# A change to a kernel

A Trainium2 kernel in Tile. Each change is traced through the code before it is run; then its result is given, and at the end why.

## The inputs

From the reference program:

~~~python
kernel_name = 'mk_cond_seq_d2_seqx_r2_cb07d2'
~~~

The reference program's inputs, by name, type and shape:

~~~text
x: float32 [32, 128, 512]
cond_2048: float32 [32, 1024]
mask_BxS_ik0: int32 [32, 128]
mask_BxSx1_fk1: float32 [32, 128, 1]
L0_cond_norm_scale: float32 [512]
L0_cond_norm_bias: float32 [512]
L0_cond_Wq: float32 [512, 512]
L0_cond_bq: float32 [512]
L0_cond_Wk: float32 [512, 512]
L0_cond_bk: float32 [512]
L0_cond_Wv: float32 [512, 512]
L0_cond_bv: float32 [512]
L0_cond_film_emb_W: float32 [1024, 1024]
L0_cond_film_emb_b: float32 [1024]
L0_cond_film_norm_scale: float32 [512]
L0_cond_film_norm_bias: float32 [512]
L0_cond_film_out_W: float32 [512, 512]
L0_cond_film_out_b: float32 [512]
L1_cond_ln_w: float32 [512]
L1_cond_ln_b: float32 [512]
L1_cond_Wq: float32 [512, 512]
L1_cond_bq: float32 [512]
L1_cond_Wk: float32 [512, 512]
L1_cond_bk: float32 [512]
L1_cond_Wv: float32 [512, 512]
L1_cond_bv: float32 [512]
L1_cond_W_emb: float32 [1024, 1024]
L1_cond_b_emb: float32 [1024]
L1_cond_ln2_w: float32 [512]
L1_cond_ln2_b: float32 [512]
L1_cond_W_out: float32 [512, 512]
L1_cond_b_out: float32 [512]
~~~

## The kernel

This version passes the check below.

~~~python
import bisect
from contextlib import ExitStack
import concourse.bass as bass
import concourse.tile as tile
from concourse import mybir
from concourse.masks import make_identity
from concourse._compat import with_exitstack
F32 = mybir.dt.float32
I32 = mybir.dt.int32
AF = mybir.ActivationFunctionType
ALU = mybir.AluOpType
AX = mybir.AxisListType
PSUM = bass.MemoryType.PSUM
P = 128
B, T, D, E = 32, 128, 512, 1024
NC = D // P
NE = E // P
G = 2
GT = G * T
HEADS = (16, 8)
EPS = 1e-5
NEG = -3.0e38
C_LNS, C_LNB, C_BK, C_FNS, C_FNB, C_FB = 0, 4, 8, 12, 16, 20
NCOL = 28
class Buf:
    def __init__(self, kind, name):
        self.kind, self.name = kind, name
        self.ap = None
        self.left = 0
        self.free_at = 0.0
        self.writers, self.readers = {}, {}
class Kind:
    def __init__(self, pool, tag, shape, bufs, dtype=F32, queue=True):
        self.pool, self.tag, self.shape, self.bufs, self.dtype = pool, tag, shape, bufs, dtype
        self.queue = queue
        self.made, self.given = [], 0
        self.live = 0
        self.freed = [0.0] * bufs
    def new(self, name):
        b = Buf(self, f"{self.tag}_{name}")
        self.made.append(b)
        return b
class Op:
    __slots__ = ("eng", "occ", "lat", "fn", "need", "users", "wait", "ready", "due", "bufs", "lock", "table", "n", "at")
class Plan:
    HOP = {"PE": 0.17, "DVE": 0.07, "ACT": 0.07, "POOL": 0.07, "SP": 0.07}
    SAFE = {"PE": 0.0, "DVE": 0.1, "ACT": 0.1, "POOL": 0.1, "SP": 2.0}
    TAIL = {"PE": 0.13, "DVE": 0.08, "ACT": 0.12, "POOL": 0.01, "SP": 0.0}
    def __init__(self, nc):
        self.nc = nc
        self.ops = []
        self.base = 0.0
    def op(self, eng, occ, fn, reads=(), writes=(), tail=None, due=0.0, lock=False, table=None):
        o = Op()
        if tail is None:
            tail = self.TAIL[eng]
        o.eng, o.occ, o.lat, o.fn, o.lock, o.table = eng, occ, occ + tail, fn, lock, table
        o.users, o.ready, o.n, o.at = [], 0.0, len(self.ops), 0.0
        o.due = self.base + due
        need, bufs = set(), []
        for x, w in [(x, False) for x in reads] + [(x, True) for x in writes]:
            b, part = x if isinstance(x, tuple) else (x, None)
            if not isinstance(b, Buf):
                continue
            if b not in bufs:
                bufs.append(b)
            parts = set(b.writers) | set(b.readers) if part is None else {part, None}
            for p in parts:
                if p in b.writers:
                    need.add(b.writers[p])
                if w:
                    need.update(b.readers.get(p, ()))
            if w:
                if part is None:
                    b.writers, b.readers = {}, {}
                b.writers[part] = o
                b.readers[part] = []
            else:
                b.readers.setdefault(part, []).append(o)
        need.discard(o)
        o.need, o.wait, o.bufs = need, len(need), bufs
        for d in need:
            d.users.append(o)
        for b in bufs:
            b.left += 1
        self.ops.append(o)
        return o
    def schedule(self):
        free, held, lock_free, dma_free, table = {}, {}, {"DVE": 0.0, "POOL": 0.0}, 0.0, None
        ready = {}
        for o in self.ops:
            if not o.wait:
                ready.setdefault(o.eng, []).append(o)
        done = []
        while any(ready.values()):
            best = None
            for eng, waiting in ready.items():
                f = free.get(eng, 0.0)
                first, able = None, []
                for o in waiting:
                    at = max(f, o.ready)
                    ok = True
                    for b in o.bufs:
                        if b.ap is None and b.kind is not None and not getattr(b, "placed", False):
                            k = b.kind
                            if k.live >= k.bufs or (k.queue and k.made[k.given] is not b):
                                ok = False
                                break
                            at = max(at, k.freed[0])
                    if not ok:
                        continue
                    if o.lock:
                        at = max(at, lock_free["POOL" if eng == "DVE" else "DVE"])
                    able.append((at, o))
                    first = at if first is None else min(first, at)
                if first is None:
                    continue
                slack = 0.25 if eng == "PE" else 0.1
                at, o = min((x for x in able if x[0] <= first + slack), key=lambda x: (x[1].due, x[1].n))
                if best is None or at < best[0]:
                    best = at, o
            if best is None:
                raise RuntimeError("no place for any tile")
            at, o = best
            occ, lat = o.occ, o.lat
            if o.eng == "ACT" and o.table and o.table != table:
                occ, lat, table = occ + 1.3, lat + 1.3, o.table
            if o.eng == "SP":
                begin = max(at + occ, dma_free)
                dma_free = begin + o.lat
                end, free["SP"] = dma_free + 1.95, at + o.occ
            else:
                end, free[o.eng] = at + lat, at + occ
            if o.lock:
                lock_free[o.eng] = at + occ
            o.at = at
            ready[o.eng].remove(o)
            done.append(o)
            for b in o.bufs:
                if not getattr(b, "placed", False):
                    b.placed = True
                    if b.kind is not None:
                        k = b.kind
                        k.live += 1
                        k.freed.pop(0)
                        if k.queue:
                            k.given += 1
                b.left -= 1
                b.free_at = max(b.free_at, end)
                if not b.left and b.kind is not None:
                    b.kind.live -= 1
                    bisect.insort(b.kind.freed, b.free_at + self.HOP["DVE"])
            for u in o.users:
                u.wait -= 1
                u.ready = max(u.ready, end + (self.HOP[u.eng] + self.SAFE[o.eng] if u.eng != o.eng else 0.0))
                if not u.wait:
                    ready.setdefault(u.eng, []).append(u)
        if len(done) != len(self.ops):
            raise RuntimeError("operations left over")
        return done
    def emit(self):
        for o in self.schedule():
            for b in o.bufs:
                if b.ap is None:
                    k = b.kind
                    b.ap = k.pool.tile(k.shape, k.dtype, tag=k.tag, name=b.name, bufs=k.bufs)
            o.fn()
PACKED = (0.75, 1.12)
def mm(n, cols, transpose=False):
    return n * (0.109 if transpose else 2 * max(0.112, cols / 1200 + 0.003))
def dve(n):
    return 0.074 + n / 970
def act(n, pointers=0, psum=True):
    return (0.05 if psum else 0.093) + 0.093 * pointers + n / 1200
def pool(n, both=True):
    return 0.16 + n / 480 if both else n / 512
@with_exitstack
def two_linear_attention_layers(
    ctx: ExitStack,
    tc: tile.TileContext,
    x: bass.AP,
    condT: bass.AP,
    mask0: bass.AP,
    mask0T: bass.AP,
    mask1: bass.AP,
    mask1T: bass.AP,
    cols: bass.AP,
    rows: bass.AP,
    Wk0: bass.AP,
    Wq0: bass.AP,
    Wv0: bass.AP,
    Wo0: bass.AP,
    We0: bass.AP,
    Wk1: bass.AP,
    Wq1: bass.AP,
    Wv1: bass.AP,
    Wo1: bass.AP,
    We1: bass.AP,
    out: bass.AP,
):
    nc = tc.nc
    sb = ctx.enter_context(tc.tile_pool(name="sb", bufs=1))
    dr = ctx.enter_context(tc.tile_pool(name="dr", bufs=B, space=bass.MemoryType.DRAM))
    ps = ctx.enter_context(tc.tile_pool(name="ps", bufs=8, space=PSUM))
    plan = Plan(nc)
    op = plan.op
    def fixed(tag, shape, dtype=F32):
        return Kind(sb, tag, shape, 1, dtype).new("c")
    def kind(tag, shape, bufs, dtype=F32):
        return Kind(sb, tag, shape, bufs, dtype)
    bank = Kind(ps, "bank", [P, 512], 8, queue=False)
    def load(dst, src, nbytes, reads=(), part=None, due=0.0):
        def go():
            nc.sync.dma_start(out=dst.ap if part is None else part(dst.ap), in_=src)
        op("SP", 0.43, go, reads, [dst], tail=nbytes / 330e3 - 0.43, due=due)
    ident = fixed("ident", [P, P])
    fold = fixed("fold", [P, B])
    mhalf = fixed("mhalf", [P, G])
    atts = [fixed(f"att{i}", [P, G, NC, P]) for i in range(2)]
    op("POOL", 0.6, lambda: make_identity(nc, ident.ap), (), [ident])
    op("POOL", 0.2, lambda: nc.gpsimd.memset(mhalf.ap, -0.5), (), [mhalf])
    def make_fold():
        for j in range(P // B):
            nc.vector.tensor_copy(fold.ap[j * B : (j + 1) * B, :], ident.ap[j * B : (j + 1) * B, j * B : (j + 1) * B])
    op("DVE", 0.5, make_fold, [ident], [fold])
    for t in atts:
        op("POOL", 2.3, lambda t=t: nc.gpsimd.memset(t.ap, 0.0), (), [t], due=20)
    cols_sb = fixed("cols", [P, 2 * NCOL])
    nanf = fixed("nanf", [P, B])
    cT = fixed("cT", [P, NE, B])
    m0T = fixed("m0T", [P, B], I32)
    keep = [fixed("keep0", [P, B]), fixed("keep1", [P, B])]
    k_rows = kind("rows", [P, 3, D], 2)
    k_w = {
        "k": kind("wk", [P, 7, 2, D // 2], 1),
        "qv": kind("wqv", [P, 7, 2, D], 1),
        "o": kind("wo", [P, 7, 2, D // 2], 1),
    }
    W, R = {}, {}
    src = {
        ("k", 0): (Wk0,), ("qv", 0): (Wq0, Wv0), ("o", 0): (Wo0,),
        ("k", 1): (Wk1,), ("qv", 1): (Wq1, Wv1), ("o", 1): (Wo1,),
    }
    def load_w(w, L, due):
        t = W[w, L] = k_w[w].new(str(L))
        for kh in range(2):
            for nh in range(2):
                i = 2 * kh + nh
                s = src[w, L][nh if w == "qv" else 0].rearrange("(h c p) n -> h p c n", h=2, p=P)[kh]
                if w != "qv":
                    s = s[:, :, nh * (D // 2) : (nh + 1) * (D // 2)]
                op("SP", 0.43, lambda t=t, i=i, s=s: nc.sync.dma_start(out=t.ap[:, i], in_=s), (), [(t, i)],
                   tail=(1.6 if w == "qv" else 0.8) - 0.43, due=due)
    def sum_w(w, L, due):
        t, n = W[w, L], 2 * D if w == "qv" else D
        for i, x, y in ((5, 3, 1), (1, 1, 0), (4, 3, 1), (6, 2, 4)):
            op("DVE", dve(n), lambda i=i, x=x, y=y: nc.vector.tensor_tensor(t.ap[:, i], t.ap[:, x], t.ap[:, y], ALU.subtract),
               [(t, x), (t, y)], [(t, i)], due=due, lock=True)
    def load_rows(L, due):
        t = R[L] = k_rows.new(str(L))
        load(t, rows[3 * L : 3 * L + 3].partition_broadcast(P), 3 << 18, due=due)
    def col(L, c):
        return cols_sb.ap[:, L * NCOL + c : L * NCOL + c + 1]
    def colb(L, c, n):
        return cols_sb.ap[:, L * NCOL + c : L * NCOL + c + n].unsqueeze(2).to_broadcast([P, n, B])
    k_mb = kind("mb", [P, GT], 2)
    k_mi = kind("mi", [P, GT], 2, I32)
    k_x = kind("x", [P, G, D], 4)
    xs = {}
    k_x1 = Kind(dr, "x1", [T, D], B)
    x1 = [k_x1.new(str(b)) for b in range(B)]
    def load_x(j, L, due):
        t = xs[j, L] = k_x.new(f"{j}_{L}")
        for b in range(G):
            s = x1[j * G + b]
            op("SP", 0.43, lambda b=b, s=s: nc.sync.dma_start(out=t.ap[:, b, :], in_=s.ap if L else x[j * G + b]),
               [s] if L else (), [(t, b)], tail=0.37, due=due)
    plan.base = -1000.0
    load_x(0, 0, 0)
    masks = {}
    def load_mask(j, L, due):
        t = masks[j, L] = (k_mb if L else k_mi).new(f"{j}_{L}")
        src = (mask1 if L else mask0)[j * G : (j + 1) * G]
        load(t, src.rearrange("b t -> (b t)").partition_broadcast(P), 1 << 17, due=due)
    load(cols_sb, cols, 1 << 15, due=1)
    load_w("k", 0, 1)
    load_mask(0, 0, 3)
    load_rows(0, 4)
    load_w("qv", 0, 5)
    load_x(1, 0, 7)
    load_mask(1, 0, 7)
    load(cT, condT.rearrange("(c p) b -> p c b", p=P), 1 << 17, due=8)
    load(m0T, mask0T, 1 << 14, due=8)
    load(keep[1], mask1T, 1 << 14, due=8)
    op("DVE", 0.6, lambda: nc.vector.tensor_scalar(keep[0].ap, m0T.ap, 1.0, None, ALU.not_equal), [m0T], [keep[0]])
    fa = [fixed(f"fa{L}", [P, NC, B]) for L in range(2)]
    fc = [fixed(f"fc{L}", [P, NC, B]) for L in range(2)]
    k_we = kind("we", [P, 4, D], 1)
    k_y = kind("y", [P, G, D], 2)
    k_ss = kind("ss", [P, NE, B], 1)
    def film(L, We):
        e = [bank.new(f"em{L}_{h}") for h in range(2)]
        for h in range(2):
            for half in range(2):
                w = k_we.new(f"{L}_{h}_{half}")
                load(w, We[half * 4 * P : (half + 1) * 4 * P, h * D : (h + 1) * D].rearrange("(c p) n -> p c n", p=P), 1 << 20, due=10 + 2 * h + half)
                def go(h=h, half=half, w=w):
                    for j in range(4):
                        nc.tensor.matmul(
                            e[h].ap[j * B : (j + 1) * B, :],
                            cT.ap[:, 4 * half + j, :],
                            w.ap[:, j, :],
                            start=(half == 0),
                            stop=(half == 1),
                            tile_position=(0, j * B),
                        )
                op("PE", mm(1, 512) + 0.095, go, [cT, w], [e[h]], due=12 + 2 * h + half)
        esb = k_y.new(f"e{L}")
        for h in range(2):
            op("ACT", act(512), lambda h=h: nc.scalar.copy(esb.ap[:, h, :], e[h].ap), [e[h]], [(esb, h)], due=14)
        tp = bank.new(f"etp{L}")
        def total():
            for c in range(NE):
                nc.tensor.matmul(
                    tp.ap[:, c * B : (c + 1) * B], esb.ap[:, c // NC, c % NC * P : (c % NC + 1) * P], fold.ap, start=True, stop=True
                )
        op("PE", mm(NE, B), total, [esb, fold], [tp], due=15)
        ss = k_ss.new(str(L))
        sc, sh = (lambda: ss.ap[:, 0:NC, :]), (lambda: ss.ap[:, NC:NE, :])
        def rest():
            t = tp.ap[:, : NE * B].rearrange("p (c b) -> p c b", b=B)
            nc.vector.tensor_tensor(ss.ap, t, colb(L, C_FB, NE), ALU.add)
        op("DVE", dve(256), rest, [tp, cols_sb], [ss], due=16)
        op("DVE", dve(128), lambda: nc.vector.tensor_scalar(sc(), sc(), 1.0, None, ALU.add), [ss], [ss], due=16)
        op("DVE", dve(128), lambda: nc.vector.tensor_tensor(fa[L].ap, sc(), colb(L, C_FNS, NC), ALU.mult), [ss, cols_sb], [fa[L]], due=16)
        op("DVE", dve(128), lambda: nc.vector.tensor_tensor(fc[L].ap, sc(), colb(L, C_FNB, NC), ALU.mult), [ss, cols_sb], [fc[L]], due=16)
        op("DVE", dve(128), lambda: nc.vector.tensor_tensor(fc[L].ap, fc[L].ap, sh(), ALU.add), [ss, fc[L]], [fc[L]], due=16)
    op("ACT", act(256), lambda: nc.scalar.activation(cT.ap, cT.ap, AF.Silu), [cT], [cT], table="silu", due=9)
    film(0, We0)
    load_w("o", 0, 18)
    plan.base = -900.0
    film(1, We1)
    k_some = kind("some", [P, G], 3)
    k_norm = {
        s: (kind("st" + s, [P, G, 6], 3), kind("mv" + s, [P, G, 2], 3), kind("rstd" + s, [P, G], 3))
        for s in "ab"
    }
    k_z = kind("z", [P, G, D], 2)
    k_xnT = kind("xnT", [P, NC, GT], 2)
    k_S = {s: kind("S" + s, [P, 4, 2, T], 2) for s in "xh"}
    k_kT = kind("kT", [P, NC, G, T], 2)
    k_km = kind("kmax", [P, NC, G], 3)
    k_ks = kind("ksum", [P, NC, G], 3)
    k_q = kind("q", [P, D], 4)
    k_v = kind("v", [P, D], 4)
    k_qm = kind("qmax", [P, 16], 4)
    k_rq = kind("rq", [P, 16], 4)
    k_qb = kind("qb", [P, 4, G, NC, 32], 2)
    k_qT = kind("qT", [P, G, NC, T], 2)
    k_k = kind("k", [P, D], 2)
    k_hT = kind("hT", [P, NC, GT], 2)
    def sums(s, a, n, due, key):
        S = k_S[s].new(n)
        A = lambda i, h: (lambda: a.ap[:, 2 * h : 2 * h + 2, i * T : (i + 1) * T])
        A11, A12, A21, A22 = A(0, 0), A(0, 1), A(1, 0), A(1, 1)
        at = lambda i: (lambda: S.ap[:, i])
        a11, a12, a21, a22 = ([(a, key(c, i)) for c in (2 * h, 2 * h + 1)] for i in range(G) for h in range(2))
        for i, x, y, f, r in (
            (2, A11, A21, ALU.subtract, a11 + a21),
            (0, A21, A22, ALU.add, a21 + a22),
            (1, at(0), A11, ALU.subtract, a11 + [(S, 0)]),
            (3, A12, at(1), ALU.subtract, a12 + [(S, 1)]),
        ):
            op("POOL", pool(2 * T), lambda i=i, x=x, y=y, f=f: nc.gpsimd.tensor_tensor(S.ap[:, i], x(), y(), f), r, [(S, i)], due=due, lock=True)
        return {
            1: (A11, a11, 0), 2: (A12, a12, 2), 3: (at(3), [(S, 3)], 3), 4: (A22, a22, 6),
            5: (at(0), [(S, 0)], 1), 6: (at(1), [(S, 1)], 4), 7: (at(2), [(S, 2)], 5),
        }
    def norm(srcb, s, n, due, apart):
        st, mv, rstd = (k.new(n) for k in k_norm[s])
        for b in range(G):
            op("DVE", dve(512), lambda b=b: nc.vector.bn_stats(st.ap[:, b, :], srcb.ap[:, b, :]), [(srcb, b)], [(st, b)], due=due)
            op("DVE", 0.1, lambda b=b: nc.vector.bn_aggr(mv.ap[:, b, :], st.ap[:, b, :]), [(st, b)], [(mv, b)], due=due)
        for b in [slice(0, 1), slice(1, 2)] if apart else [slice(0, G)]:
            key = [(rstd, i) for i in range(G)[b]]
            op("DVE", 0.075, lambda b=b: nc.vector.tensor_scalar(rstd.ap[:, b], mv.ap[:, b, 1], EPS, None, ALU.add), [(mv, i) for _, i in key], key, due=due)
            op("POOL", 0.65, lambda b=b: nc.gpsimd.tensor_tensor(rstd.ap[:, b], rstd.ap[:, b], mhalf.ap[:, b], ALU.pow), [mhalf], key, due=due)
        return mv, rstd
    def job(j, L, far, edge, plain):
        n = f"{j}_{L}"
        H = HEADS[L]
        dh = D // H
        b0 = j * G
        xg = xs[j, L]
        rows_sb = R[L]
        row = lambda i: rows_sb.ap[:, i, :]
        if (j, L) not in masks:
            load_mask(j, L, -30)
        if L == 0:
            mi, mb, some = masks[j, L], k_mb.new(n), k_some.new(n)
            op("DVE", 0.25, lambda: nc.vector.tensor_scalar(mb.ap, mi.ap, 1.0, NEG, ALU.is_equal, ALU.mult), [mi], [mb], due=0, lock=True)
            op("DVE", dve(256), lambda: nc.vector.tensor_reduce(some.ap, mb.ap.rearrange("p (b t) -> p b t", b=G), AX.X, ALU.max), [mb], [some], due=0)
            op("DVE", 0.1, lambda: nc.vector.tensor_scalar(some.ap, some.ap, 0.5 * NEG, None, ALU.is_ge), [some], [some], due=10)
            op("DVE", 0.12, lambda: nc.vector.reciprocal(some.ap, some.ap), [some], [some], due=10)
            op("DVE", 0.1, lambda: nc.vector.tensor_scalar(nanf.ap[:, b0 : b0 + G], some.ap, 0.0, None, ALU.mult), [some], [(nanf, j)], due=10)
        else:
            mb = masks[j, L]
            op("DVE", 0.25, lambda: nc.vector.tensor_scalar(mb.ap, mb.ap, 1.0, 1.0e6, ALU.subtract, ALU.mult), [mb], [mb], due=0, lock=True)
        mv, rstd = norm(xg, "a", n, -24, edge)
        z = k_z.new(n)
        for b in range(G):
            op("DVE", 0.46, lambda b=b: nc.vector.tensor_scalar(
                z.ap[:, b, :], xg.ap[:, b, :], mv.ap[:, b, 0:1], rstd.ap[:, b : b + 1], ALU.subtract, ALU.mult),
                [(xg, b), (mv, b), (rstd, b)], [(z, b)], due=-22, lock=True)
            if L == 0:
                op("POOL", pool(512), lambda b=b: nc.gpsimd.tensor_tensor(xg.ap[:, b, :], xg.ap[:, b, :], row(2), ALU.add),
                   [rows_sb], [(xg, b)], due=20, lock=True)
            else:
                op("DVE", 0.663, lambda b=b: nc.vector.scalar_tensor_tensor(
                    xg.ap[:, b, :], xg.ap[:, b, :], nanf.ap[:, b0 + b : b0 + b + 1], row(2), ALU.add, ALU.add),
                   [rows_sb, (nanf, j)], [(xg, b)], due=20, lock=True)
        xnT = k_xnT.new(n)
        for c2 in range(NC // 2):
            tp = bank.new(f"xtp{n}_{c2}")
            def go(c2=c2, tp=tp):
                for i in range(2):
                    c = 2 * c2 + i
                    for b in range(G):
                        nc.tensor.transpose(tp.ap[:, (i * G + b) * T : (i * G + b + 1) * T], z.ap[:, b, c * P : (c + 1) * P], ident.ap)
            op("PE", mm(4, P, True), go, [z, ident], [tp], due=-21)
            for i in range(2):
                c = 2 * c2 + i
                op("ACT", act(GT, 2), lambda c=c, i=i, tp=tp: nc.scalar.activation(
                    xnT.ap[:, c, :], tp.ap[:, i * GT : (i + 1) * GT], AF.Identity, bias=col(L, C_LNB + c), scale=col(L, C_LNS + c)),
                    [tp, cols_sb], [(xnT, c)], due=-21)
        left = None if plain else sums("x", xnT, n, -20, lambda c, i: c)
        kT, km, ks = k_kT.new(n), k_km.new(n), k_ks.new(n)
        kw = W["k", L]
        Ak, Bk, Ck, Ek = (bank.new(f"k{c}{n}") for c in "abce")
        def kprod(i, t, first=True, due=5):
            a, made, quarter = left[i]
            def go():
                for m in range(2):
                    for c in range(2):
                        nc.tensor.matmul(t.ap[:, m * T : (m + 1) * T], kw.ap[:, quarter, c, m * P : (m + 1) * P], a()[:, c, :],
                                         start=(first and m == 0 and c == 0), stop=(c == 1), skip_group_check=True)
            op("PE", mm(4, T), go, made + [(kw, quarter)], [t], due=due)
        def kcopy(i, h, due=5):
            for m in range(2):
                op("ACT", act(T, 1), lambda m=m: nc.scalar.activation(
                    kT.ap[:, 2 * h + m, i, :], Ak.ap[:, m * T : (m + 1) * T], AF.Identity, bias=col(L, C_BK + 2 * h + m)),
                    [Ak, cols_sb], [(kT, (i, h, m))], due=due)
        def kadd(i, h, t, due=6):
            op("DVE", dve(GT), lambda: nc.vector.tensor_tensor(
                kT.ap[:, 2 * h : 2 * h + 2, i, :], kT.ap[:, 2 * h : 2 * h + 2, i, :], t.ap[:, :GT].rearrange("p (m t) -> p m t", m=2), ALU.add),
                [t], [(kT, (i, h, m)) for m in range(2)], due=due)
        if plain:
            for m in range(NC):
                kp = bank.new(f"kp{m}{n}")
                def go(m=m, kp=kp):
                    for c in range(NC):
                        nc.tensor.matmul(kp.ap[:, :GT], kw.ap[:, 2 * (c // 2) + m // 2, c % 2, m % 2 * P : (m % 2 + 1) * P], xnT.ap[:, c, :],
                                         start=(c == 0), stop=(c == NC - 1))
                op("PE", mm(4, GT), go, [xnT, (kw, m // 2), (kw, 2 + m // 2)], [kp], due=5)
                op("ACT", act(GT, 1), lambda m=m, kp=kp: nc.scalar.activation(
                    kT.ap[:, m], kp.ap[:, :GT].rearrange("p (b t) -> p b t", b=G), AF.Identity, bias=col(L, C_BK + m)),
                    [kp, cols_sb], [(kT, (b, m // 2, m % 2)) for b in range(G)], due=5)
        else:
            kprod(1, Ak)
            kcopy(0, 0)
            kprod(2, Bk)
            kadd(0, 0, Bk)
            kprod(6, Ak, False)
            kcopy(0, 1)
            kprod(4, Ck)
            kprod(7, Ak, False)
            kcopy(1, 1)
            kcopy(1, 0)
            kprod(5, Ek)
            kadd(1, 1, Ek)
            kadd(1, 0, Ck)
            kprod(3, Ek, False)
            kadd(0, 1, Ek)
        for h in range(2):
            hs_ = slice(2 * h, 2 * h + 2)
            parts = [(kT, (i, h, m)) for i in range(G) for m in range(2)]
            op("POOL", pool(2 * GT), lambda hs_=hs_: nc.gpsimd.tensor_tensor(
                kT.ap[:, hs_].rearrange("p m b t -> p m (b t)"), kT.ap[:, hs_].rearrange("p m b t -> p m (b t)"),
                mb.ap.unsqueeze(1).to_broadcast([P, 2, GT]), ALU.add), [mb], parts, due=8, lock=True)
            op("DVE", dve(512), lambda hs_=hs_: nc.vector.tensor_reduce(km.ap[:, hs_], kT.ap[:, hs_], AX.X, ALU.max, negate=True),
               parts, [(km, h)], due=8)
            for m in (2 * h, 2 * h + 1):
                for b in range(G):
                    op("ACT", act(T, 1, False) + 0.093, lambda m=m, b=b: nc.scalar.activation(
                        kT.ap[:, m, b, :], kT.ap[:, m, b, :], AF.Exp, bias=km.ap[:, m, b : b + 1], accum_out=ks.ap[:, m, b : b + 1]),
                        [(km, h)], [(kT, (b, h, m - 2 * h)), (ks, h)], table="exp", due=8)
            op("DVE", 0.08, lambda hs_=hs_: nc.vector.reciprocal(ks.ap[:, hs_], ks.ap[:, hs_]), [], [(ks, h)], due=9)
            if L == 0:
                op("POOL", pool(512, False), lambda hs_=hs_: nc.gpsimd.tensor_tensor(
                    kT.ap[:, hs_].rearrange("p m b t -> p (m b) t"), kT.ap[:, hs_].rearrange("p m b t -> p (m b) t"),
                    ks.ap[:, hs_].rearrange("p m b -> p (m b)").unsqueeze(2).to_broadcast([P, 2 * G, T]), ALU.mult),
                    [(ks, h)], parts, due=9, lock=True)
        nbs = [f"{n}_{b}" for b in range(G)]
        qs, vs = [k_q.new(x) for x in nbs], [k_v.new(x) for x in nbs]
        qms, rqs = [k_qm.new(x) for x in nbs], [k_rq.new(x) for x in nbs]
        wqv = W["qv", L]
        Aq, Bq, Cq, Eq = (bank.new(f"q{c}{n}") for c in "abce")
        def qprod(i, t, first=True, due=11):
            a, made, quarter = left[i]
            def go():
                for c in range(2):
                    nc.tensor.matmul(t.ap, a()[:, c, :], wqv.ap[:, quarter, c, :], start=(first and c == 0), stop=(c == 1), skip_group_check=not first)
            op("PE", mm(2, 512), go, made + [(wqv, quarter)], [t], due=due)
        def qcopy(dst, i, due):
            op("DVE", dve(512), lambda: nc.vector.tensor_tensor(dst.ap, Aq.ap, row(i), ALU.add), [Aq, rows_sb], [dst], due=due)
        def qadd(dst, t, due):
            op("DVE", dve(512), lambda: nc.vector.tensor_tensor(dst.ap, dst.ap, t.ap, ALU.add), [t], [dst], due=due)
        if plain:
            for b in range(G):
                for h, dst in enumerate((qs[b], vs[b])):
                    qp = bank.new(f"qp{b}{h}{n}")
                    def go(b=b, h=h, qp=qp):
                        for c in range(NC):
                            nc.tensor.matmul(qp.ap, xnT.ap[:, c, b * T : (b + 1) * T], wqv.ap[:, 2 * (c // 2) + h, c % 2, :],
                                             start=(c == 0), stop=(c == NC - 1))
                    op("PE", mm(4, 512), go, [xnT, (wqv, h), (wqv, 2 + h)], [qp], due=11 + 4 * h + 2 * b)
                    op("DVE", dve(512), lambda h=h, dst=dst, qp=qp: nc.vector.tensor_tensor(dst.ap, qp.ap, row(h), ALU.add),
                       [qp, rows_sb], [dst], due=13 + 4 * h + 2 * b)
        else:
            qprod(1, Aq, due=11)
            qcopy(qs[0], 0, 12)
            qprod(2, Bq, due=13)
            qadd(qs[0], Bq, 14)
            qprod(6, Aq, False, 15)
            qcopy(vs[0], 1, 16)
            qprod(4, Cq, due=17)
            qprod(7, Aq, False, 18)
            qcopy(vs[1], 1, 19)
            qcopy(qs[1], 0, 19)
            qadd(qs[1], Cq, 20)
            qprod(5, Eq, due=20)
            qadd(vs[1], Eq, 21)
            qprod(3, Eq, False, 22)
            qadd(vs[0], Eq, 23)
        for b in range(G):
            q, qm, rq = qs[b], qms[b], rqs[b]
            d = 16 + 6 * b
            qh = lambda q=q: q.ap.rearrange("p (h e) -> p h e", h=H)
            op("DVE", dve(512), lambda qh=qh, qm=qm: nc.vector.tensor_reduce(qm.ap[:, :H], qh(), AX.X, ALU.max), [q], [qm], due=d)
            op("POOL", pool(512, False), lambda qh=qh, qm=qm: nc.gpsimd.tensor_tensor(
                qh(), qh(), qm.ap[:, :H].unsqueeze(2).to_broadcast([P, H, dh]), ALU.subtract), [qm], [q], due=d, lock=True)
            op("ACT", act(512, 0, False), lambda q=q: nc.scalar.activation(q.ap, q.ap, AF.Exp), [], [q], table="exp", due=d)
            op("DVE", dve(512), lambda qh=qh, rq=rq: nc.vector.tensor_reduce(rq.ap[:, :H], qh(), AX.X, ALU.add), [q], [rq], due=d + 4)
            op("DVE", 0.12, lambda rq=rq: nc.vector.reciprocal(rq.ap[:, :H], rq.ap[:, :H]), [], [rq], due=d + 4)
        qT = k_qT.new(n)
        qTc = lambda b, m: qT.ap[:, b, m, :]
        if far:
            qb = k_qb.new(n)
            for b in range(G):
                op("DVE", dve(512), lambda b=b: nc.vector.transpose(
                    qb.ap[:, :, b], qs[b].ap.rearrange("t (c j f) -> t j c f", c=NC, j=4)), [qs[b]], [(qb, b)], due=20 + 5 * b)
            for i in range(4):
                for j_ in range(4):
                    op("SP", 0.655, lambda i=i, j_=j_: nc.sync.dma_start(
                        out=qT.ap[j_ * 32 : (j_ + 1) * 32, :, :, i * 32 : (i + 1) * 32], in_=qb.ap[i * 32 : (i + 1) * 32, j_]), [qb], [(qT, (i, j_))], tail=0.1 - 0.655, due=20)
        else:
            for b in range(G):
                tq = bank.new(f"tq{nbs[b]}")
                def go(tq=tq, b=b):
                    for m in range(NC):
                        nc.tensor.transpose(tq.ap[:, m * P : (m + 1) * P], qs[b].ap[:, m * P : (m + 1) * P], ident.ap)
                op("PE", mm(4, P, True), go, [qs[b], ident], [tq], due=20 + 5 * b)
                op("ACT", act(512), lambda tq=tq, b=b: nc.scalar.copy(
                    qT.ap[:, b], tq.ap.rearrange("p (m t) -> p m t", m=NC)), [tq], [(qT, b)], due=20 + 5 * b)
        y = k_y.new(n)
        ks_ = []
        for b in range(G):
            nb = f"{n}_{b}"
            tk, k = bank.new(f"tk{nb}"), k_k.new(nb)
            d = 20 + 5 * b
            ks_.append(k)
            def go(tk=tk, b=b):
                for m in range(NC):
                    nc.tensor.transpose(tk.ap[:, m * P : (m + 1) * P], kT.ap[:, m, b, :], ident.ap)
            op("PE", mm(4, P, True), go, [(kT, (b, m // 2, m % 2)) for m in range(NC)] + [ident], [tk], due=d)
            op("ACT", act(512, 1), lambda k=k, tk=tk, b=b: nc.scalar.activation(
                k.ap, tk.ap, AF.Copy, scale=keep[L].ap[:, b0 + b : b0 + b + 1]), [tk, keep[L]], [k], due=d)
        pa, att = bank.new(f"pa{n}"), atts[j % 2]
        def go(pa=pa):
            for b in range(G):
                lhs, rhs = (vs[b], ks_[b]) if L == 0 else (ks_[b], vs[b])
                for m in range(NC):
                    for g in range(4):
                        h0 = m * P + g * 32 // dh * dh
                        nc.tensor.matmul(pa.ap[g * 32 : (g + 1) * 32, (b * NC + m) * dh : (b * NC + m + 1) * dh],
                                         lhs.ap[:, m * P + g * 32 : m * P + (g + 1) * 32], rhs.ap[:, h0 : h0 + dh],
                                         start=True, stop=True, tile_position=(0, g * 32))
        op("PE", PACKED[L], go, ks_ + vs, [pa], due=21)
        for g in range(P // dh):
            r = slice(g * dh, (g + 1) * dh)
            blocks = lambda r=r: pa.ap[r, : G * NC * dh].rearrange("p (b m e) -> p b m e", b=G, m=NC)
            if L == 0:
                op("ACT", 0.375, lambda r=r, blocks=blocks: nc.scalar.copy(att.ap[r, :, :, r], blocks()), [pa], [(att, g)], due=22)
            else:
                op("DVE", dve(512), lambda r=r, blocks=blocks: nc.vector.tensor_tensor(
                    att.ap[r, :, :, r].rearrange("p b m e -> p m b e"), blocks().rearrange("p b m e -> p m b e"),
                    ks.ap[r].unsqueeze(3).to_broadcast([dh, NC, G, dh]), ALU.mult),
                    [pa, ks], [(att, g)], due=22)
        for b in range(G):
            rq = rqs[b]
            nb = f"{n}_{b}"
            d = 20 + 5 * b
            py = bank.new(f"py{nb}")
            def go(py=py, b=b):
                for m in range(NC):
                    nc.tensor.matmul(py.ap[:, m * P : (m + 1) * P], qTc(b, m), att.ap[:, b, m, :], start=True, stop=True)
            op("PE", mm(4, P), go, [qT if far else (qT, b)] + [(att, g) for g in range(P // dh)], [py], due=d + 3)
            hs = lambda a: a.rearrange("p (h e) -> p h e", h=H)
            op("DVE", dve(512), lambda py=py, rq=rq, b=b: nc.vector.tensor_tensor(
                hs(y.ap[:, b, :]), hs(py.ap), rq.ap[:, :H].unsqueeze(2).to_broadcast([P, H, dh]), ALU.mult), [py, rq], [(y, b)], due=d + 4)
        mv2, rstd2 = norm(y, "b", n, 30, edge)
        hT = k_hT.new(n)
        for b in range(G):
            op("DVE", 0.46, lambda b=b: nc.vector.tensor_scalar(
                y.ap[:, b, :], y.ap[:, b, :], mv2.ap[:, b, 0:1], rstd2.ap[:, b : b + 1], ALU.subtract, ALU.mult),
                [(mv2, b), (rstd2, b)], [(y, b)], due=32, lock=True)
            tp = bank.new(f"htp{n}_{b}")
            def go(tp=tp, b=b):
                for c in range(NC):
                    nc.tensor.transpose(tp.ap[:, c * T : (c + 1) * T], y.ap[:, b, c * P : (c + 1) * P], ident.ap)
            op("PE", mm(4, P, True), go, [(y, b), ident], [tp], due=33)
            for c in range(NC):
                op("ACT", act(T, 2), lambda c=c, b=b, tp=tp: nc.scalar.activation(
                    hT.ap[:, c, b * T : (b + 1) * T], tp.ap[:, c * T : (c + 1) * T], AF.Silu,
                    bias=fc[L].ap[:, c, b0 + b : b0 + b + 1], scale=fa[L].ap[:, c, b0 + b : b0 + b + 1]),
                    [tp, fa[L], fc[L]], [(hT, (c, b))], table="silu", due=34)
        left = sums("h", hT, n, 35, lambda c, i: (c, i))
        ow = W["o", L]
        hf = D // 2
        Ao, Bo, Co, Eo = (bank.new(f"o{c}{n}") for c in "abce")
        def oprod(i, t, first=True, due=36):
            a, made, quarter = left[i]
            def go():
                for c in range(2):
                    nc.tensor.matmul(t.ap[:, :hf], a()[:, c, :], ow.ap[:, quarter, c, :], start=(first and c == 0), stop=(c == 1), skip_group_check=not first)
            op("PE", mm(2, hf), go, made + [(ow, quarter)], [t], due=due)
        def oadd(i, h, t, due=37):
            s = slice(h * hf, (h + 1) * hf)
            op("DVE", dve(hf), lambda: nc.vector.tensor_tensor(xg.ap[:, i, s], xg.ap[:, i, s], t.ap[:, :hf], ALU.add),
               [(xg, i), t], [(xg, (i, h))], due=due)
        oprod(1, Ao)
        oadd(0, 0, Ao)
        oprod(2, Bo)
        oadd(0, 0, Bo)
        oprod(6, Ao, False)
        oadd(0, 1, Ao)
        oprod(4, Co)
        oadd(1, 0, Co)
        oprod(7, Ao, False)
        oadd(1, 0, Ao)
        oadd(1, 1, Ao)
        oprod(5, Eo)
        oadd(1, 1, Eo)
        oprod(3, Eo, False)
        oadd(0, 1, Eo)
        for b in range(G):
            r = [(xg, b), (xg, (b, 0)), (xg, (b, 1))]
            if L == 0:
                dst = x1[b0 + b]
                op("SP", 0.43, lambda b=b, dst=dst: nc.sync.dma_start(out=dst.ap, in_=xg.ap[:, b, :]), r, [dst], tail=0.37, due=40)
            else:
                op("SP", 0.43, lambda b=b: nc.sync.dma_start(out=out[b0 + b], in_=xg.ap[:, b, :]), r, (), tail=0.37, due=40)
    STEP = 31.0
    FAR = lambda i: 0 < i < 2 * B // G - 1
    for i in range(2 * B // G):
        L, j = divmod(i, B // G)
        plan.base = i * STEP
        if i == B // G:
            load_w("k", 1, -20)
            load_rows(1, -15)
            load_w("qv", 1, -10)
            load_w("o", 1, -5)
            sum_w("k", 1, -5)
            sum_w("qv", 1, 0)
            sum_w("o", 1, 25)
        if (j, L) not in xs:
            load_x(j, L, -30.0)
        if i == 0:
            sum_w("o", 0, 30)
        job(j, L, FAR(i), i in (0, 2 * B // G - 1), i == 0)
        if i == 0:
            sum_w("k", 0, 15)
            sum_w("qv", 0, 22)
    with tc.manual_schedule():
        plan.emit()
_OUTS = [((B, T, D), "float32")]
def kernel(**inputs):
    import numpy as _np
    import concourse.bacc as _bacc
    import concourse.tile as _tile
    from concourse import mybir as _mybir
    from concourse.bass_utils import run_bass_kernel_spmd as _run
    a = {k: _np.asarray(v) for k, v in inputs.items()}
    L0, L1 = (lambda k: a["L0_cond_" + k]), (lambda k: a["L1_cond_" + k])
    vectors = [
        L0("norm_scale"), L0("norm_bias"), L0("bk"), L0("film_norm_scale"), L0("film_norm_bias"), L0("film_emb_b"),
        L1("ln_w"), L1("ln_b"), L1("bk"), L1("ln2_w"), L1("ln2_b"), L1("b_emb"),
    ]
    m0 = a["mask_BxS_ik0"]
    m1 = a["mask_BxSx1_fk1"].reshape(B, T)
    given = {
        "x": a["x"],
        "condT": a["cond_2048"].T,
        "mask0": m0,
        "mask0T": m0.T,
        "mask1": m1,
        "mask1T": m1.T,
        "cols": _np.concatenate([v.reshape(-1, P) for v in vectors]).T,
        "rows": _np.stack([L0("bq"), L0("bv"), L0("film_out_b"), L1("bq"), L1("bv"), L1("b_out")]),
        "Wk0": L0("Wk"), "Wq0": L0("Wq"), "Wv0": L0("Wv"), "Wo0": L0("film_out_W"), "We0": L0("film_emb_W"),
        "Wk1": L1("Wk"), "Wq1": L1("Wq"), "Wv1": L1("Wv"), "Wo1": L1("W_out"), "We1": L1("W_emb"),
    }
    nc = _bacc.Bacc("TRN2", target_bir_lowering=False, num_devices=1)
    arrays, args = {}, []
    for name, v in given.items():
        v = _np.ascontiguousarray(v)
        arrays[f"in_{name}_dram"] = v
        args.append(nc.dram_tensor(f"in_{name}_dram", v.shape, _mybir.dt.from_np(v.dtype), kind="ExternalInput").ap())
    for i, (shape, dtype) in enumerate(_OUTS):
        dt = _mybir.dt.from_np(_np.dtype(dtype))
        args.append(nc.dram_tensor(f"out_{i}_dram", shape, dt, kind="ExternalOutput").ap())
    with _tile.TileContext(nc) as tc:
        two_linear_attention_layers(tc, *args)
    r = _run(nc, [arrays], core_ids=[0])
    return r.results[0]["out_0_dram"]
~~~

## The check

Each version is built for the chip and then run in the instruction-level simulator with its race detector on. The run must end, and the outputs must be finite and agree with the reference within bounds. A version can fail by a data race, a semaphore race, a deadlock, NaN or inf, wrong values, a read of memory that it has not written, or a refusal by the build. The simulator fills memory that was never written with NaN and refuses most reads of bytes that still belong to an earlier tile. Tile gives a tile its slot at its first write; tiles of one tag take their slots in the order in which the code first writes them, while other ready work may be reordered; a deadlock over slots is found when the kernel is built.

## Change 1, to the kernel above

~~~diff
--- before.py
+++ after.py
@@ -181,7 +181,6 @@
     x: bass.AP,
     condT: bass.AP,
     mask0: bass.AP,
-    mask0T: bass.AP,
     mask1: bass.AP,
     mask1T: bass.AP,
     cols: bass.AP,
@@ -228,8 +227,7 @@
     cols_sb = fixed("cols", [P, 2 * NCOL])
     nanf = fixed("nanf", [P, B])
     cT = fixed("cT", [P, NE, B])
-    m0T = fixed("m0T", [P, B], I32)
-    keep = [fixed("keep0", [P, B]), fixed("keep1", [P, B])]
+    keep = fixed("keep", [P, B])
     k_rows = kind("rows", [P, 3, D], 2)
     k_w = {
         "k": kind("wk", [P, 7, 2, D // 2], 1),
@@ -290,9 +288,7 @@
     load_x(1, 0, 7)
     load_mask(1, 0, 7)
     load(cT, condT.rearrange("(c p) b -> p c b", p=P), 1 << 17, due=8)
-    load(m0T, mask0T, 1 << 14, due=8)
-    load(keep[1], mask1T, 1 << 14, due=8)
-    op("DVE", 0.6, lambda: nc.vector.tensor_scalar(keep[0].ap, m0T.ap, 1.0, None, ALU.not_equal), [m0T], [keep[0]])
+    load(keep, mask1T, 1 << 14, due=8)
     fa = [fixed(f"fa{L}", [P, NC, B]) for L in range(2)]
     fc = [fixed(f"fc{L}", [P, NC, B]) for L in range(2)]
     k_we = kind("we", [P, 4, D], 1)
@@ -342,7 +338,7 @@
     film(1, We1)
     k_some = kind("some", [P, G], 3)
     k_norm = {
-        s: (kind("st" + s, [P, G, 6], 3), kind("mv" + s, [P, G, 2], 3), kind("rstd" + s, [P, G], 3))
+        s: (kind("st" + s, [P, G, 6], 3), kind("mv" + s, [P, G, 2], 3), kind("rstd" + s, [P, G], 3), kind("nmr" + s, [P, G], 3))
         for s in "ab"
     }
     k_z = kind("z", [P, G, D], 2)
@@ -357,7 +353,8 @@
     k_rq = kind("rq", [P, 16], 4)
     k_qb = kind("qb", [P, 4, G, NC, 32], 2)
     k_qT = kind("qT", [P, G, NC, T], 2)
-    k_k = kind("k", [P, D], 2)
+    k_kb = kind("kb", [P, 4, G, NC, 32], 1)
+    k_k = kind("k", [P, G, D], 2)
     k_hT = kind("hT", [P, NC, GT], 2)
     def sums(s, a, n, due, key):
         S = k_S[s].new(n)
@@ -377,7 +374,7 @@
             5: (at(0), [(S, 0)], 1), 6: (at(1), [(S, 1)], 4), 7: (at(2), [(S, 2)], 5),
         }
     def norm(srcb, s, n, due, apart):
-        st, mv, rstd = (k.new(n) for k in k_norm[s])
+        st, mv, rstd, nmr = (k.new(n) for k in k_norm[s])
         for b in range(G):
             op("DVE", dve(512), lambda b=b: nc.vector.bn_stats(st.ap[:, b, :], srcb.ap[:, b, :]), [(srcb, b)], [(st, b)], due=due)
             op("DVE", 0.1, lambda b=b: nc.vector.bn_aggr(mv.ap[:, b, :], st.ap[:, b, :]), [(st, b)], [(mv, b)], due=due)
@@ -385,7 +382,9 @@
             key = [(rstd, i) for i in range(G)[b]]
             op("DVE", 0.075, lambda b=b: nc.vector.tensor_scalar(rstd.ap[:, b], mv.ap[:, b, 1], EPS, None, ALU.add), [(mv, i) for _, i in key], key, due=due)
             op("POOL", 0.65, lambda b=b: nc.gpsimd.tensor_tensor(rstd.ap[:, b], rstd.ap[:, b], mhalf.ap[:, b], ALU.pow), [mhalf], key, due=due)
-        return mv, rstd
+            op("DVE", 0.09, lambda b=b: nc.vector.scalar_tensor_tensor(
+                nmr.ap[:, b], mv.ap[:, b, 0], -1.0, rstd.ap[:, b], ALU.mult, ALU.mult), key + [(mv, i) for _, i in key], [(nmr, i) for _, i in key], due=due)
+        return rstd, nmr
     def job(j, L, far, edge, plain):
         n = f"{j}_{L}"
         H = HEADS[L]
@@ -406,12 +405,12 @@
         else:
             mb = masks[j, L]
             op("DVE", 0.25, lambda: nc.vector.tensor_scalar(mb.ap, mb.ap, 1.0, 1.0e6, ALU.subtract, ALU.mult), [mb], [mb], due=0, lock=True)
-        mv, rstd = norm(xg, "a", n, -24, edge)
+        rstd, nmr = norm(xg, "a", n, -24, edge)
         z = k_z.new(n)
         for b in range(G):
-            op("DVE", 0.46, lambda b=b: nc.vector.tensor_scalar(
-                z.ap[:, b, :], xg.ap[:, b, :], mv.ap[:, b, 0:1], rstd.ap[:, b : b + 1], ALU.subtract, ALU.mult),
-                [(xg, b), (mv, b), (rstd, b)], [(z, b)], due=-22, lock=True)
+            op("ACT", act(512, 2, False), lambda b=b: nc.scalar.activation(
+                z.ap[:, b, :], xg.ap[:, b, :], AF.Identity, bias=nmr.ap[:, b : b + 1], scale=rstd.ap[:, b : b + 1]),
+                [(xg, b), (nmr, b), (rstd, b)], [(z, b)], due=-22)
             if L == 0:
                 op("POOL", pool(512), lambda b=b: nc.gpsimd.tensor_tensor(xg.ap[:, b, :], xg.ap[:, b, :], row(2), ALU.add),
                    [rows_sb], [(xg, b)], due=20, lock=True)
@@ -572,30 +571,41 @@
                 op("PE", mm(4, P, True), go, [qs[b], ident], [tq], due=20 + 5 * b)
                 op("ACT", act(512), lambda tq=tq, b=b: nc.scalar.copy(
                     qT.ap[:, b], tq.ap.rearrange("p (m t) -> p m t", m=NC)), [tq], [(qT, b)], due=20 + 5 * b)
-        y = k_y.new(n)
-        ks_ = []
-        for b in range(G):
-            nb = f"{n}_{b}"
-            tk, k = bank.new(f"tk{nb}"), k_k.new(nb)
-            d = 20 + 5 * b
-            ks_.append(k)
-            def go(tk=tk, b=b):
-                for m in range(NC):
-                    nc.tensor.transpose(tk.ap[:, m * P : (m + 1) * P], kT.ap[:, m, b, :], ident.ap)
-            op("PE", mm(4, P, True), go, [(kT, (b, m // 2, m % 2)) for m in range(NC)] + [ident], [tk], due=d)
-            op("ACT", act(512, 1), lambda k=k, tk=tk, b=b: nc.scalar.activation(
-                k.ap, tk.ap, AF.Copy, scale=keep[L].ap[:, b0 + b : b0 + b + 1]), [tk, keep[L]], [k], due=d)
+        y, k = k_y.new(n), k_k.new(n)
+        if far:
+            kb = k_kb.new(n)
+            for b in range(G):
+                op("DVE", dve(512), lambda b=b: nc.vector.transpose(
+                    kb.ap[:, :, b], kT.ap[:, :, b, :].rearrange("p m (i t) -> p i m t", i=4)),
+                    [(kT, (b, m // 2, m % 2)) for m in range(NC)], [(kb, b)], due=18 + b)
+            for i in range(4):
+                for j_ in range(4):
+                    op("SP", 0.655, lambda i=i, j_=j_: nc.sync.dma_start(
+                        out=k.ap[i * 32 : (i + 1) * 32].rearrange("t b (m f) -> t b m f", m=NC)[:, :, :, j_ * 32 : (j_ + 1) * 32],
+                        in_=kb.ap[j_ * 32 : (j_ + 1) * 32, i]), [kb], [(k, (i, j_))], tail=0.1 - 0.655, due=18)
+        else:
+            for b in range(G):
+                tk = bank.new(f"tk{n}_{b}")
+                def go(tk=tk, b=b):
+                    for m in range(NC):
+                        nc.tensor.transpose(tk.ap[:, m * P : (m + 1) * P], kT.ap[:, m, b, :], ident.ap)
+                op("PE", mm(4, P, True), go, [(kT, (b, m // 2, m % 2)) for m in range(NC)] + [ident], [tk], due=20 + 5 * b)
+                op("ACT", act(512), lambda tk=tk, b=b: nc.scalar.copy(k.ap[:, b], tk.ap), [tk], [(k, b)], due=20 + 5 * b)
+        if L == 1:
+            for b in range(G):
+                op("ACT", act(512, 1, False), lambda b=b: nc.scalar.activation(
+                    vs[b].ap, vs[b].ap, AF.Copy, scale=keep.ap[:, b0 + b : b0 + b + 1]), [keep], [vs[b]], due=19 + 5 * b)
         pa, att = bank.new(f"pa{n}"), atts[j % 2]
         def go(pa=pa):
             for b in range(G):
-                lhs, rhs = (vs[b], ks_[b]) if L == 0 else (ks_[b], vs[b])
+                lhs, rhs = (vs[b].ap, k.ap[:, b]) if L == 0 else (k.ap[:, b], vs[b].ap)
                 for m in range(NC):
                     for g in range(4):
                         h0 = m * P + g * 32 // dh * dh
                         nc.tensor.matmul(pa.ap[g * 32 : (g + 1) * 32, (b * NC + m) * dh : (b * NC + m + 1) * dh],
-                                         lhs.ap[:, m * P + g * 32 : m * P + (g + 1) * 32], rhs.ap[:, h0 : h0 + dh],
+                                         lhs[:, m * P + g * 32 : m * P + (g + 1) * 32], rhs[:, h0 : h0 + dh],
                                          start=True, stop=True, tile_position=(0, g * 32))
-        op("PE", PACKED[L], go, ks_ + vs, [pa], due=21)
+        op("PE", PACKED[L], go, [k] + vs, [pa], due=21)
         for g in range(P // dh):
             r = slice(g * dh, (g + 1) * dh)
             blocks = lambda r=r: pa.ap[r, : G * NC * dh].rearrange("p (b m e) -> p b m e", b=G, m=NC)
@@ -618,12 +628,12 @@
             hs = lambda a: a.rearrange("p (h e) -> p h e", h=H)
             op("DVE", dve(512), lambda py=py, rq=rq, b=b: nc.vector.tensor_tensor(
                 hs(y.ap[:, b, :]), hs(py.ap), rq.ap[:, :H].unsqueeze(2).to_broadcast([P, H, dh]), ALU.mult), [py, rq], [(y, b)], due=d + 4)
-        mv2, rstd2 = norm(y, "b", n, 30, edge)
+        rstd2, nmr2 = norm(y, "b", n, 30, edge)
         hT = k_hT.new(n)
         for b in range(G):
-            op("DVE", 0.46, lambda b=b: nc.vector.tensor_scalar(
-                y.ap[:, b, :], y.ap[:, b, :], mv2.ap[:, b, 0:1], rstd2.ap[:, b : b + 1], ALU.subtract, ALU.mult),
-                [(mv2, b), (rstd2, b)], [(y, b)], due=32, lock=True)
+            op("ACT", act(512, 2, False), lambda b=b: nc.scalar.activation(
+                y.ap[:, b, :], y.ap[:, b, :], AF.Identity, bias=nmr2.ap[:, b : b + 1], scale=rstd2.ap[:, b : b + 1]),
+                [(nmr2, b), (rstd2, b)], [(y, b)], due=32)
             tp = bank.new(f"htp{n}_{b}")
             def go(tp=tp, b=b):
                 for c in range(NC):
@@ -712,7 +722,6 @@
         "x": a["x"],
         "condT": a["cond_2048"].T,
         "mask0": m0,
-        "mask0T": m0.T,
         "mask1": m1,
         "mask1T": m1.T,
         "cols": _np.concatenate([v.reshape(-1, P) for v in vectors]).T,
~~~

### Trace

1. The hunks in order.
 - The `mask0T` parameter goes.
 - `m0T` and the pair `keep[0]`/`keep[1]` become one tile `keep`, loaded from `mask1T`; the DVE `not_equal` goes.
 - `k_norm` gains a fourth kind, `nmr`, [P, G], 3 bufs, for "a" and "b".
 - New kind `kb`, [P, 4, G, NC, 32], 1 buf; `k` grows from [P, D] to [P, G, D], still 2 bufs.
 - `norm` adds a DVE `scalar_tensor_tensor` and returns `rstd, nmr`.
 - `z` moves from DVE to an ACT Identity.
 - Keys: far jobs use a DVE transpose plus 16 SP DMAs into `k`; edge jobs keep PE plus an ACT copy; L == 1 scales `vs[b]` by `keep`.
 - `pa` reads slices of `k`.
 - The second norm moves to ACT in the same way.
 - The host dictionary drops `mask0T`.

2. Arguments. The parameters now run x, condT, mask0, mask1, mask1T, cols, rows, and the dictionary has the same order. No later line names `mask0T`, `m0T` or `keep[L]`. This closes.

3. Is the L0 mask lost with `keep[0]`? In L == 0 a masked t gets `mb` = 1.0 * NEG = -3e38, added to kT before the max. With one kept t the max is ordinary, so exp of about -3e38 is 0 and the key column is already zero. With all t masked, `some` becomes 0, its reciprocal is inf, and `nanf` is NaN, so that batch was NaN under either code. The factor was redundant.

4. Does moving the L1 mask to v keep the sum? pa sums over t of k[t]*v[t], so a factor keep[t] may sit on either operand. Both are [P = t, ...], and `keep.ap[:, b0 + b : b0 + b + 1]` is one value per t. The op writes `[vs[b]]` whole, so `need` takes the last `qadd` writer, and `pa` then needs this op. Values agree and the order is recorded.

5. `nmr` arithmetic: (mean * -1) * rstd; z = x*rstd + nmr = (x - mean)*rstd. Shapes for slice(0, 2): `mv.ap[:, b, 0]` is [P, 2], `rstd.ap[:, b]` [P, 2], `nmr.ap[:, b]` [P, 2]. For an edge job slice(0, 1) gives [P, 1]. Keys list (rstd, i) and (mv, i), with the pow on POOL as last writer of rstd. The z op reads (nmr, b), which exists in both forms. For y, the op writes (y, b) in place, and its need includes the writer and the bn_stats readers. ScalarE's scale and bias may be [128,1] pointer operands, as the Trainium skill's "ScalarE: Activation LUTs" states. It closes.

6. Far transpose indices. kT[p, m, b, t] has feature m*128 + p. Input view is p i m t', output `kb.ap[:, :, b]` is [128, 4, 4, 32]. VectorE transposes 32x32 blocks, so kb[j*32 + t', i, b, m, f] = kT[j*32 + f, m, b, i*32 + t']. The DMA takes kb rows j, slot i, to k rows i*32 + t', columns m*128 + j*32 + f.
 - First pair (0,0): rows 0..31, columns m*128 + 0..31.
 - Middle pair (1,2): k rows 32..63 from kb rows 64..95, columns m*128 + 64..95, right.
 - Last pair (3,3): rows 96..127, columns m*128 + 96..127.
 The 16 pairs cover all of k: 4*32 rows by 4*32 columns per chunk. Both sides are [32, 2, 4, 32] with partitions in dim 0. It closes.

7. Ordering. The transpose for b reads every (kT, (b, h, m)); exp, and in L0 the POOL multiply, write those same keys. Each DMA reads `[kb]` whole, so both b writers are needed. `pa` reads `k` whole, so all 16 (k, (i, j_)) writers are needed. In an edge job (k, b) has two writers, both needed. Nothing is left unordered.

8. Could the single `kb` slot lock up? kb(j+1) waits for kb(j)'s 16 DMAs; those need a slot of k, freed by pa(j-2). pa(j-2) does not need kb(j). The chain runs backwards only, and far jobs give up their two tk banks. No cycle appears.

9. Space. `kb` is 4*2*4*32*4 = 4096 B per partition, and `k` grows by 2*2048 = 4096 B, so a full sum is due. Small tiles are padded to 32 B.
 - ident 512, fold 128, mhalf 32, atts 8192, cols 224, nanf 128, cT 1024, keep 128: 10368.
 - rows 2*6144 = 12288: 22656.
 - wk 14336, wqv 28672, wo 14336: 80000.
 - mb 2048, mi 2048, x 4*4096 = 16384: 100480.
 - fa and fc 2048, we 8192, y 8192, ss 1024: 119936.
 - some 96, st 2*3*64 = 384, mv 192, rstd 192, nmr 192: 120992.
 - z 8192, xnT 8192, Sx and Sh 16384, kT 8192: 161952.
 - kmax and ksum 192, q 8192, v 8192, qmax and rq 512: 179040.
 - qb 8192, qT 8192, kb 4096, k 8192, hT 8192: 215904.

10. Against what limit? The Trainium skill's "SBUF — State Buffer" gives 224 KiB active less 16 KiB of descriptor scratch on trn2: 229376 - 16384 = 212992 B. The new total exceeds it by 2912 B. The old total is 215904 - 4096 - 4096 - 192 + 256 = 207776 B, which fits with 5216 B spare, in line with the earlier pass.

11. Can slots overlap? All tags live in one pool `sb`, opened for the whole kernel, and each tag reserves its own `bufs` slots; only equal tags share. `we`, `ss` and `mi` are used early but stay reserved. No printed line shrinks or closes them, and even without padding the small tiles return only a few hundred bytes, short of 2912.

12. Weighing. The mask move, the norm on ACT, the block transpose and the dependency keys all close. The remaining fault is space: 215904 B wanted against 212992 B, met at build on every schedule. The doubt is whether the builder really withholds the full 16 KiB of scratch, since the limit is stated as approximate. The forecast is a refusal by the build for lack of SBUF.

Verdict before the run: the build refuses it (chance of passing: 22 in 100).

### Result

The version was refused by the build.

~~~text
ValueError: Not enough space for pool "sb" with 210.84375 kb per partition, max_allocated=0 in MemoryType.SB. There was 207.8740234375 kb per partition left
  Pool allocated at kernel.py:201
  line 742, in kernel: two_linear_attention_layers(tc, *args)
~~~

## Trying a fix

Steps 9 and 10 found this: pool "sb" asks 210.84375 kb, the 215904 B of step 9, against 207.8740234375 kb left, 212863 B, so 3041 B too many. A repair must free these; one `k` buffer frees 4096 B and still holds a job's keys, as the old pair did.

~~~diff
--- before.py
+++ after.py
@@ -355,5 +355,5 @@
     k_qT = kind("qT", [P, G, NC, T], 2)
     k_kb = kind("kb", [P, 4, G, NC, 32], 1)
-    k_k = kind("k", [P, G, D], 2)
+    k_k = kind("k", [P, G, D], 1)
     k_hT = kind("hT", [P, NC, GT], 2)
     def sums(s, a, n, due, key):
~~~

The pool falls to 211808 B, 206.84375 kb, which leaves 1055 B. The next job's `k` now waits for this job's `pa`, which reads `k` whole; `pa` needs nothing of the next job, and `schedule` places a `k` write only once the slot is free, so no cycle is expected. Remaining risk: the last job's `tk` banks waiting for `k`, or a fault that the refusal hid in the new DMAs or the ACT norms. Chance of passing: 85 in 100.

The patched version passed the check.

The patched version fits and passes: the build found room and no slot deadlock, and the simulator run gave right values; it was not run on a chip. The patch cures the fault and keeps the rest of the change. It gives up the second `k` slot: the next job's `k` writes wait for this job's `pa`, as with the old pair. One `qb` buffer instead of two would also free 4096 B, untested.

## Why change 1 failed

By the rule for pools, each tag keeps its own `bufs` slots, sized to its largest tile, for as long as the pool is open, and without `offset=` only equal tags share. Pool `sb` is open for the whole kernel, so a tile used briefly still counts in full. Before the change the total of 207776 B left 5087 B free. Neither `kb` nor the wider `k` alone exceeds that room; together they do.

On a chip. The build refuses this version, so no program exists and nothing reaches a chip.

The trace in hindsight. The forecast was right, and steps 9 to 11 decided it.

Step 10, "exceeds it by 2912 B": the excess is 3041 B, because the builder had 129 B less than the 212992 B derived from the skill page's approximate figure. For the same reason "5216 B spare" should be 5087 B.

Step 7, "(k, b) has two writers": each key (k, b) has one ACT copy as writer; the tile `k` has two over both b.

The result settles step 12's doubt whether the scratch is really withheld, and confirms the 32 B padding. The trace named no second fault, and the patched version's pass showed none.

To carry over. When a change adds a tile kind, widens one or raises its `bufs` in an SBUF pool, add up every tag's largest tile, padded, times its `bufs`, over all SBUF pools open at the same time, and compare the sum with about 208 KiB per partition on trn2. That figure is approximate: here the builder had 129 B less.
